# A change to a kernel

A Trainium2 kernel in raw Bass. Each change is traced through the code before it is run; then its result is given, and at the end why.

## The kernel

This version passes the check below. Parts that the changes do not touch are left out, as marked.

~~~python
import concourse.bass as bass
from concourse import mybir
from concourse.alu_op_type import AluOpType as ALU
from contextlib import ExitStack
F32 = mybir.dt.float32
BF16 = mybir.dt.bfloat16
I32 = mybir.dt.int32
ACT = mybir.ActivationFunctionType
AX = mybir.AxisListType
P = 128
KEY_BIAS = 0x10000000
FIELD = 0x1FFF
# ... lines 13 to 56 left out
PLANS = {"first": sort_plan(FIRST_W, True), "second": sort_plan(SECOND_W, True), "route": sort_plan(ROUTE_W, False)}
WIDTHS = {"first": FIRST_W, "second": SECOND_W, "route": ROUTE_W}
TURNS = {net: [s for s in PLANS[net][0] if s[0] == "turn"] for net in PLANS}
def gnn_ffn_kernel(nc, x, src, dst, gnn_W, gnn_b, W_gat, att_src, att_dst, b_gat, ln_gamma, ln_beta,
# ... lines 61 to 64 left out
    EXP, _, HID = W1.shape
    HEADS = att_src.shape[0]
    FEAT = HEADS * EXP
    ROW = FEAT + 2 * HEADS
    DX = D + ROW
    WX = DX + ROW
    NX = DX + 6
    KC = D // P
    FC = HID // P
    NB = -(-N // P)
    NBP = NB + 1
    TAIL = N - (NB - 1) * P
    CHUNKS = 2
    RAW_W = (500, 1101)
    MORE = 64
    C_E = (P * RAW_W[0], P * 1024 + MORE * (RAW_W[1] - 1024))
    C_COUNTED = (C_E[0], P * RAW_W[1])
    C_W = (FIRST_W, SECOND_W)
    assert sum(C_E) == E1
    WIN = 2
# ... lines 85 to 90 left out
    C_WINS = [-(-e // G) for e in C_E]
    C_STEPS = [w + NB - 1 for w in C_WINS]
    WIN_FROM, STEP_FROM = (0, C_WINS[0]), (0, C_STEPS[0])
    WINS, STEPS = sum(C_WINS), sum(C_STEPS)
    halves = lambda n: [(0, n)] if n <= 300 else [(0, n // 2), (n // 2, n)]
    STEP_PARTS = [halves(n) for n in C_STEPS]
# ... lines 97 to 101 left out
    HQ = 10
    DIGITS_FROM, DIGITS_END = 64, 24
    ROUTE_MARKS = 98
    MARKS = NB
    GG = EXP - 1
    CHT = 4
    NCH = NB // CHT
    REST = NB - NCH * CHT
    GW = -(-(E2 + P * MARKS) // (P * GG * NCH))
    HCOLS = E2_W
    TG = (E2 + P * MARKS) // P
    LAST_W = TG - GW * (GG * NCH - 1)
# ... lines 114 to 119 stand in the diff
    ctx = ExitStack()
    with ctx:
        dram = lambda n, s, d=F32: nc.dram_tensor(n, s, d, kind="Internal").ap()
        brow_d = dram("brow_d", (3, WX), BF16)
        keys2_d = dram("keys2_d", (P * ROUTE_W,), I32)
        h_d = dram("h_d", (NBP * P, DX))
        xT_d = dram("xT_d", (P, NBP, KC * P))
        tab_d = dram("tab_d", (P * NBP, ROW))
        y_d = dram("y_d", (NB * P, EXP, D))
        sums_d = dram("sums_d", (P * TG, ROW))
        def sb(name, shape, dt=F32):
            return ctx.enter_context(nc.sbuf_tensor(name, shape, dt))
        def sem(name):
            return ctx.enter_context(nc.semaphore(name))
        BLOCKS = {net: -(-WIDTHS[net] // P) for net in WIDTHS}
        T_W = {net: BLOCKS[net] * P for net in WIDTHS}
        SORT_AREA = max(2 * T_W["route"] + 2 * E2_W + FIRST_W * 2 + 2 * RAW_W[1] + C_STEPS[1] + 2 * HCOLS + STEPS, 11460)
        big = sb("big", [P, NBP * NX + SORT_AREA])
        nodes = big[:, 0:NBP * NX]
        nodes3 = nodes.rearrange("p (n c) -> p n c", c=NX)
        node_stats = nodes3[:, :, DX:NX]
        o = NBP * NX
# ... lines 142 to 148 left out
        edge_rows = big[:, raw_at:raw_at + 2 * FIRST_W + 2 * RAW_W[1]]
        ROWS_AT = (0, 2 * FIRST_W)
        rows_raw, cols_raw = [], []
        for c in range(CHUNKS):
            rows_raw.append(big[:, o:o + RAW_W[c]].bitcast(I32))
            cols_raw.append(big[:, o + (FIRST_W, RAW_W[1])[c]:o + (FIRST_W, RAW_W[1])[c] + RAW_W[c]].bitcast(I32))
            o += 2 * (FIRST_W, RAW_W[1])[c]
        tile_rows = [edge_rows[:, ROWS_AT[c]:ROWS_AT[c] + C_W[c]] for c in range(CHUNKS)]
        tile_cols = [edge_rows[:, ROWS_AT[c] + (FIRST_W, RAW_W[1])[c]:ROWS_AT[c] + (FIRST_W, RAW_W[1])[c] + C_W[c]].bitcast(I32)
                     for c in range(CHUNKS)]
        block_over = big[:, o:o + C_STEPS[1]]
        o += C_STEPS[1]
# ... lines 161 to 164 left out
        assert o <= NBP * NX + SORT_AREA
        area = [NBP * NX]
        def over(*shape):
            size = 1
            for d in shape:
# ... lines 170 to 172 left out
            if len(shape) == 1:
                return columns
            if len(shape) == 2:
                return columns.rearrange("p (a b) -> p a b", a=shape[0])
            return columns.rearrange("p (a b c) -> p a b c", a=shape[0], b=shape[1])
        edge_ring = over(GG, GW, ROW)
        head_row = over(ROW)
        gat_slot = over(GG, GW).bitcast(I32)
        b_first, b_in, b_reset = over(GW), over(GW), over(GW)
        e_blk = over(GW, HEADS)
        m_run = over(GW + 1, HEADS)
        expo = over(GW, 2 * HEADS)
        keep = over(GW, HEADS)
# ... lines 186 to 193 left out
        nsum = over(NB, ROW)
# ... lines 195 to 199 left out
        assert area[0] <= NBP * NX + SORT_AREA
        gathered = sb("gathered", [P, RING, WIN, DX])
        flat = gathered[:, :, :, :].rearrange("p r t c -> p (r t c)")
# ... lines 203 to 211 stand in the diff
        wraw = flat[:, 8 * D + 4 * DX:10 * D + 4 * DX].rearrange("p (k c) -> p k c", k=KC)
        wt = flat[:, 10 * D + 4 * DX:10 * D + 4 * DX + KC * WX].rearrange("p (k c) -> p k c", k=KC)
# ... lines 214 to 217 left out
        ident = sb("ident", [P, P])
        iota_c = sb("iota_c", [P, P])
# ... lines 220 to 222 left out
        bits = sb("bits", [P, 1], I32)
        sign = sb("sign", [P, 1])
# ... lines 225 to 232 stand in the diff
        ring_tab = late[32:33, 0:STEPS].bitcast(I32)
        node_tab = late[64:65, 0:STEPS].bitcast(I32)
# ... lines 235 to 237 left out
        assert 2 * STEPS + LAY_MAX <= CHT * KC * P + NBP * ROW
        xc = late[:, 0:CHT * KC * P].rearrange("p (n c) -> p n c", n=CHT)
        table = late[:, CHT * KC * P:].rearrange("p (n f) -> p n f", f=ROW)
# ... lines 241 to 247 left out
        IDX_W = GW * GG * NCH
        flags = sb("flags", [P, IDX_W + 2 * (TG + 1)])
        edge_idx = flags[:, 0:IDX_W].bitcast(I32)
# ... lines 251 to 256 stand in the diff
        brow = mid[0:1, 1216:1216 + 2 * WX].rearrange("p (a c) -> p a c", a=2)
        brow_parts = late[0:1, 0:3 * WX // 2].bitcast(BF16).rearrange("p (a c) -> p a c", a=3)
# ... lines 259 to 261 left out
        wg = sb("wg", [P, KC, ROW])
# ... lines 263 to 270 left out
        tails_t = step_iota[0:NS, 0:4 * P].rearrange("p (a c) -> p a c", a=4)
# ... lines 272 to 275 left out
        SPILL_PARTS = [(a, min(a + BANK_NODES, NB), at) for a, at in zip(range(0, NB, BANK_NODES), (6, 7, 0))]
        head_node = sb("head_node", [P, 2])
        head_i = sb("head_i", [P, 3], I32)
        ps = ctx.enter_context(nc.psum_tensor("ps", [P, 8 * 512], F32))
        bank = lambda b: ps[:, b * 512:(b + 1) * 512]
        h_banks = [ps[:, b * 512:(b + 2) * 512].rearrange("p (t c) -> p t c", t=2) for b in (2, 6)]
        ps_step = [bank(2 + j)[:, 0:DX] for j in range(PRING)]
# ... lines 283 to 288 stand in the diff
                S[name] = sem(name)
            return S[name]
        raw_in, w_in, w2_in = [s("raw_in0"), s("raw_in1")], s("w_in"), s("w2_in")
# ... lines 292 to 313 left out
        xn2_ready, xn2_turned, xT2_ready = s("xn2_ready"), s("xn2_turned"), s("xT2_ready")
        xT_stored = [s("xT_stored0"), s("xT_stored1")]
        wg_ready, wg_summed = s("wg_ready"), s("wg_summed")
# ... lines 317 to 322 stand in the diff
        head_in, block_steps, block_expo, block_exp, block_summed = (
            s("head_in"), s("block_steps"), s("block_expo"), s("block_exp"), s("block_summed"))
        block_stored = [s(f"block_stored{g}") for g in range(GG)]
# ... lines 326 to 353 left out
        UNITS = NBP // 2
# ... lines 355 to 368 left out
        stat_tiles = lambda gap: range(min(STAT_FIRST + STAT_TILES * gap, NBP), min(STAT_FIRST + STAT_TILES * (gap + 1), NBP))
        NORM_PARTS = X_PARTS
        VAR_GAP = {-(-(NORM_PARTS[m + 1] - STAT_FIRST) // STAT_TILES): m for m in (1, 2)}
        COST = {"low": 1.37, "high": 1.35, "flip": 0.5, "lay": 1.2, "tiles": 5.0, "keys": 4.0, "save": 0.3, "flags": 9.0}
        def place(entries, first, last):
            total = sum(COST.get(entry[0], 0.7) for _, entry in entries)
            where, at, spent = [], first, 0.0
            for net, entry in entries:
                at = max(at, first + int((last - first - 8) * spent / total))
# ... lines 378 to 401 left out
        for at, net, entry in SIDE:
# ... lines 403 to 412 left out
        def upper_halves(net, which):
# ... lines 414 to 416 left out
            rest = max(width - whole - d, 0)
# ... lines 418 to 433 left out
        def _(sp):
# ... lines 435 to 445 left out
            for q, a in enumerate((att_src, att_dst)):
                sp.dma_start(att[:, q, :], a.rearrange("(o h) e -> o (h e)", o=1).to_broadcast([P, FEAT])).then_inc(wg_in, 16)
# ... lines 448 to 451 left out
            for raw, edges in ((rows_raw[1], src), (cols_raw[1], dst)):
                split = C_E[0] + P * 1024
                sp.dma_start(raw[:, 0:1024], edges[C_E[0]:split].rearrange("(p t) -> p t", p=P)).then_inc(raw_in[1], 16)
                sp.dma_start(raw[0:MORE, 1024:RAW_W[1]], edges[split:E1].rearrange("(p t) -> p t", p=MORE)).then_inc(raw_in[1], 16)
# ... lines 456 to 458 left out
            for q, a in enumerate((b_gat, ln_gamma, ln_beta)):
                sp.dma_start(gpar[:, q, :], a.rearrange("(o f) -> o f", o=1).to_broadcast([P, FEAT])).then_inc(w2_in, 16)
# ... lines 461 to 478 left out
            def note_window(i, j):
                sp.wait_ge(rows_in[j], 32 * i + 32)
                sp.sem_inc(landed, 1)
            def free_window(w):
                steps = sp.value_load(free_tab[0:1, bass.ds(w, 1)], min_val=1, max_val=STEPS)
                sp.wait_ge(step_done, steps)
                sp.sem_inc(slot_free, 1)
# ... lines 486 to 509 left out
            sp.dma_start(tab_d.rearrange("(p n) f -> p n f", p=P), table[:, :, :]).then_inc(table_stored, 16)
            def store_xT(u, par):
                sp.wait_ge(xT2_ready, u + 1)
                sp.dma_start(xT_d[:, bass.ds(2 * u, 2), :], xT[:, par, :].rearrange("p (t c) -> p t c", t=2)).then_inc(xT_stored[par], 16)
# ... lines 514 to 519 left out
            def load_chunk(start, tiles):
                sp.dma_start(xc[:, 0:tiles, :], xT_d[:, bass.ds(start, tiles), :]).then_inc(xc_in, 16)
            def expert_outputs(i, start, tiles, next_start, blocks):
                for e in range(EXP):
                    if e == EXP - 1 and next_start is not None:
                        sp.wait_ge(up_done, (i + 1) * EXP * FC)
                        load_chunk(next_start, CHT)
                    sp.wait_ge(y_copied, EXP * i + e + 1)
                    sp.dma_start(y_d[bass.ds(start * P, tiles * P), e, :].rearrange("(n p) c -> p n c", p=P),
                                 yst[:, e % 2, 0:tiles, :]).then_inc(y_stored[e % 2], 16)
                    if blocks and e < GG:
                        k = (i - 1) * GG + e
                        width = LAST_W if next_start is None and e == GG - 1 else GW
                        sp.wait_ge(block_summed, k + 1)
                        sp.dma_start(sums_d.rearrange("(p t) f -> p t f", p=P)[:, bass.ds(k * GW, width), :],
                                     edge_ring[:, e, 0:width, :]).then_inc(block_stored[e], 16)
            load_chunk(NCH * CHT, REST)
            expert_outputs(0, NCH * CHT, REST, 0, False)
            with sp.Fori(1, NCH) as i:
                expert_outputs(i, (i - 1) * CHT, CHT, i * CHT, True)
            expert_outputs(NCH, (NCH - 1) * CHT, CHT, None, True)
            for e in range(2):
                sp.wait_ge(y_stored[e], 16 * (NCH + 1) * EXP // 2)
            def load_final(q, j):
                sp.dma_start(fin_slot[j].rearrange("p t e c -> p t (e c)"),
                             y_d[bass.ds(q * 2 * P, 2 * P), :, :].rearrange("(t p) e c -> p t (e c)", p=P)).then_inc(fin_in[j], 16)
# ... lines 546 to 560 left out
        def _(pool):
            nc.gpsimd.memset(nodes[:, (NB - 1) * NX:NBP * NX], 0.0).then_inc(consts, 1)
            nc.gpsimd.memset(ident[:, :], 0.0).then_inc(consts, 1)
            nc.gpsimd.memset(tri[:, :], 1.0).then_inc(consts, 1)
            pool.wait_ge(consts, 3)
            nc.gpsimd.affine_select(out=ident[:, :], in_=ident[:, :], compare_op=ALU.not_equal, fill=1.0, base=0,
                                    pattern=[[-1, P]], channel_multiplier=1).then_inc(consts, 1)
            nc.gpsimd.affine_select(out=tri[:, :], in_=tri[:, :], compare_op=ALU.is_ge, fill=0.0, base=0,
                                    pattern=[[1, P]], channel_multiplier=-1).then_inc(consts, 1)
            nc.gpsimd.memset(ones[:, :], 1.0).then_inc(consts, 1)
            nc.gpsimd.memset(zero_bf[:, :], 0.0).then_inc(consts, 1)
            nc.gpsimd.iota(iota_i[:, :], [[0, 1]], base=0, channel_multiplier=1).then_inc(consts, 1)
            nc.gpsimd.iota(iota_c[:, :], [[1, P]], base=0, channel_multiplier=0,
# ... lines 574 to 580 stand in the diff
                           allow_small_or_imprecise_dtypes=True).then_inc(consts, 1)
            nc.gpsimd.memset(ones_bf[:, :], 1.0).then_inc(consts, 1)
            def normalise(u):
# ... lines 584 to 606 left out
            for c in range(CHUNKS):
                pool.wait_ge(tiles_ready, c + 1)
                for w in range(C_WINS[c]):
# ... lines 610 to 612 left out
                    for t in range(WIN):
                        at = WIN * w + t
                        nc.gpsimd.indirect_dma_start(
                            gathered[:, n % RING, t, :], None, h_d[:, :],
                            bass.IndirectOffsetOnAxis(ap=tile_cols[c][:, at:at + 1], axis=0)).then_inc(rows_in[n % RING], 16)
            pool.wait_ge(table_stored, 16)
            pool.wait_ge(slot_ready, 1)
            nc.gpsimd.indirect_dma_start(
                head_row, None, tab_d[:, :], bass.IndirectOffsetOnAxis(ap=head_i[:, 0:1], axis=0)).then_inc(head_in, 16)
            def gather_block(i, g, width, first):
                pool.wait_ge(slot_ready, GG * i + g + 2)
                if not first:
                    pool.wait_ge(block_stored[g], 16 * i)
                pool.sem_inc(gathers_begun, 1)
                for q in range(width):
                    nc.gpsimd.indirect_dma_start(
# ... lines 629 to 640 stand in the diff
            for m in range(2):
                for n in range(NODE_PARTS[m], NODE_PARTS[m + 1]):
                    nc.gpsimd.indirect_dma_start(
                        nsum[:, n, :], None, sums_d[:, :],
                        bass.IndirectOffsetOnAxis(ap=end_idx[:, n:n + 1], axis=0)).then_inc(node_sums_in[m], 16)
        @block.scalar
        def _(act):
            turns_done = [0]
            def turn_copies(net, cur, way):
# ... lines 650 to 652 left out
                if net == "first":
                    nc.scalar.activation(to[:, 0:256], bank(0)[:, 0:256], ACT.Copy).then_inc(turn_copied, 1)
                    return
                nc.scalar.activation(to[:, 0:512], bank(0), ACT.Copy)
                act.wait_ge(turned, 2 * turns_done[0])
                nc.scalar.activation(to[:, 512:1024], bank(1), ACT.Copy)
                left = WIDTHS[net] - 1024
                if way == "F":
                    nc.scalar.activation(to[:, 1024:1024 + left], bank(7)[:, 0:left], ACT.Copy).then_inc(turn_copied, 1)
                else:
                    nc.scalar.activation(to[0:left, 1024:1152], bank(7)[0:left, 0:P], ACT.Copy).then_inc(turn_copied, 1)
            steps_seen = [0]
            def shade(net, turned_before, which):
# ... lines 666 to 670 left out
                for to, frm in upper_halves(net, which):
                    last = nc.scalar.activation(to, frm, ACT.Copy)
                last.then_inc(shaded, 1)
            def count_signs(q):
                c, b = divmod(q, NBP)
                if q == 0 or q == NBP:
# ... lines 677 to 680 left out
                nc.scalar.activation(junk[:, 0:RAW_W[c]], rows_raw[c], ACT.Sign, bias=thr[:, b:b + 1],
# ... lines 682 to 686 left out
            def copy_xT(u):
# ... lines 688 to 690 left out
                nc.scalar.activation(xT[:, u % 2, :], bank(4 + u % 2), ACT.Copy).then_inc(xT_ready, 1)
            def copy_h(u):
# ... lines 693 to 697 left out
                nc.scalar.activation(hst[:, par, :, :], h_banks[par][:, :, 0:DX], ACT.Copy).then_inc(h_copied, 1)
# ... lines 699 to 709 left out
            nc.scalar.activation(wt[:, :, DX:WX], wg[:, :, :], ACT.Copy).then_inc(wt_copied, 1)
# ... lines 711 to 736 left out
            def rows_of_step(k):
# ... lines 738 to 741 left out
                if starts_load(k):
                    n = load_count(k)
                    rows_at[:] = nc.values_load_multi_w_load_instructions(
                        row_tab[0:1, k:k + n], engines=(mybir.EngineType.Activation,), min_val=0, max_val=ROWS_AT[1] + C_W[1] - WIN,
                        skip_runtime_bounds_check_because="the table holds clamped columns")[1]
                nc.scalar.activation(step_rows[:, k % ROWS_RING, :], edge_rows[:, bass.ds(rows_at[k - load_start(k)], WIN)], ACT.Copy).then_inc(rows_ready, 1)
            def digit(q):
                if q >= HQ:
                    act.wait_ge(digit_done, q + 1 - HQ)
                nc.scalar.activation(oh_hi[:, q % HQ, :], digit_axis[:, 0:64], ACT.Sign, bias=dig_hi[:, q:q + 1])
                nc.scalar.activation(oh_lo[:, q % HQ, :], digit_axis[:, :], ACT.Sign, bias=dig_lo[:, q:q + 1]).then_inc(digit_ready, 1)
# ... lines 753 to 758 left out
            for k in range(STEPS):
# ... lines 760 to 770 left out
                if RING <= k < RING + NBP:
                    count_signs(NBP + k - RING)
            act.wait_ge(var_ready, 1)
            nc.scalar.activation(std[:, :], mv[:, :, 1], ACT.Sqrt).then_inc(std_ready, 1)
            def copy_xT2(u, par, first):
# ... lines 776 to 778 left out
                nc.scalar.activation(xT[:, par, :], bank(4 + par), ACT.Copy).then_inc(xT2_ready, 1)
            for par in range(2):
                copy_xT2(par, par, True)
            with act.Fori(1, UNITS // 2) as i:
# ... lines 783 to 789 stand in the diff
                        if not (first and e < 2):
# ... lines 791 to 796 stand in the diff
                    nc.scalar.activation(yst[:, e % 2, 0:tiles, :].rearrange("p n c -> p (n c)"),
                                         ps[:, 1024:1024 + tiles * D], ACT.Copy).then_inc(y_copied, 1)
                    if blocks and e < GG:
# ... lines 800 to 807 stand in the diff
                part = slice(NODE_PARTS[m], NODE_PARTS[m + 1])
                act.wait_ge(share_expo, m + 1)
                nc.scalar.activation(shares[:, :, part, :], shares[:, :, part, :], ACT.Exp).then_inc(share_exp, 1)
# ... lines 811 to 815 left out
                for k in (range(EARLY_TILES), range(EARLY_TILES, len(PE_TILES)))[m]:
                    if k >= DIAGS:
                        act.wait_ge(fin_mul, k - DIAGS + 1)
                    for e in range(EXP):
                        last = nc.scalar.activation(diags[:, k % DIAGS, e, :], ident[:, :], ACT.Copy, scale=gate[:, e, PE_TILES[k]:PE_TILES[k] + 1])
                    last.then_inc(diag_ready, 1)
        @block.tensor
        def _(pe):
            pe.wait_ge(consts, 4)
            pe.wait_ge(w_in, 48)
            for k in range(KC):
                for m in range(KC):
                    last = nc.tensor.transpose(bank(7)[:, (k * KC + m) * P:(k * KC + m + 1) * P],
                                               wraw[:, m, k * P:(k + 1) * P], ident[:, :])
# ... lines 830 to 832 left out
            for m in range(KC):
                last = nc.tensor.matmul(bank(6)[:, 0:ROW], ones[:, :], wg[:, m, :], start=(m == 0), stop=(m == KC - 1))
            last.then_inc(wg_summed, 1)
            pe.wait_ge(wg_ready, 2)
            for k in range(KC):
                for m in range(KC):
                    nc.tensor.matmul(bank(6)[:, k * ROW:(k + 1) * ROW], wraw[:, m, k * P:(k + 1) * P], wg[:, m, :],
                                     start=(m == 0), stop=(m == KC - 1))
            for m in range(KC):
                last = nc.tensor.matmul(bank(6)[0:1, KC * ROW:(KC + 1) * ROW], bcol[:, m:m + 1], wg[:, m, :], start=(m == 0), stop=(m == KC - 1))
            last.then_inc(wt_turned, 1)
            pe.wait_ge(wt_copied, 1)
            def turn_x(u, par, ready, turned_x, first, until):
# ... lines 846 to 848 left out
                for t in range(2 * KC):
                    last = nc.tensor.transpose(bank(4 + par)[:, t * P:(t + 1) * P], xn[:, par, t * P:(t + 1) * P], ident[:, :])
                last.then_inc(turned_x, 1)
            def multiply_h(u, par, first):
# ... lines 853 to 855 left out
                for t in range(2):
                    o = h_banks[par][:, t, 0:WX]
                    for k in range(KC):
                        at = (t * KC + k) * P
# ... lines 860 to 863 left out
            def turn(net, cur, way, lay=None):
# ... lines 865 to 869 left out
                width, blocks = WIDTHS[net], BLOCKS[net]
                order = [0, 1, 2, 3] if net == "first" else [0, 1, 2, 3, 8, 4, 5, 6, 7]
                first = 2 if net == "first" else 4
                for n, b in enumerate(order):
# ... lines 874 to 876 left out
                    rows = min(P, width - b * P)
# ... lines 878 to 883 left out
            def lay_steps(c, n):
# ... lines 885 to 892 left out
                if stage == 0:
                    pe.wait_ge(sums_ready, (c + 1) * NBP)
                    nc.tensor.matmul(tab[0:NB, 0:1], signsum[:, c, 0:NB], ones[:, 0:1], start=True, stop=True)
                    nc.tensor.matmul(tab[0:NB, 1:2], signsum[:, c, 1:NBP], ones[:, 0:1], start=True, stop=True).then_inc(count_done, 1)
# ... lines 897 to 919 left out
            def step(k):
# ... lines 921 to 928 left out
                for t in range(WIN):
                    last = nc.tensor.matmul(ps_step[k % PRING], onehot[:, k % RING, t, :], flat[:, bass.ds(slot + t * DX, DX)],
                                            start=(t == 0), stop=(t == WIN - 1))
                last.then_inc(step_done, 1)
            def digit(q):
                pe.wait_ge(digit_ready, q + 1)
                nc.tensor.matmul(ps_hist, oh_lo[:, q % HQ, :], oh_hi[:, q % HQ, :], start=False, stop=False).then_inc(digit_done, 1)
# ... lines 936 to 949 left out
            turn_x(1, 1, xn2_ready, xn2_turned, True, None)
            with pe.Fori(1, UNITS // 2) as i:
# ... lines 952 to 958 stand in the diff
                    for f in range(FC):
                        if not (first and e == 0 and f < 2):
                            pe.wait_ge(act_done, (i * EXP + e) * FC + f - 1)
                        for k in range(KC):
# ... lines 963 to 968 stand in the diff
                    for n in range(tiles):
                        y = ps[:, 1024 + n * D:1024 + (n + 1) * D]
                        for f in range(FC):
# ... lines 972 to 980 stand in the diff
            last.then_inc(tails_turned, 1)
            pe.wait_ge(runs_ready, 1)
            nc.tensor.transpose(bank(5)[:, 0:NS], run_s[:, 0:P], ident[0:NS, 0:NS])
            nc.tensor.transpose(bank(5)[:, NS:2 * NS], run_m[:, 0:P], ident[0:NS, 0:NS]).then_inc(runs_turned, 1)
            pe.wait_ge(spill_ready, 1)
            for a, b, at in SPILL_PARTS:
                last = nc.tensor.matmul(bank(at)[:, 0:(b - a) * NC], spill_lo, spill_hi[:, a:b, :].rearrange("p n f -> p (n f)"),
# ... lines 988 to 990 left out
            for k, n in enumerate(PE_TILES):
# ... lines 992 to 996 left out
                for e in range(EXP):
                    last = nc.tensor.matmul(bank(k % HELD)[:, 0:D], diags[:, k % DIAGS, e, :], fin_slot[q % FR][:, t, e, :],
# ... lines 999 to 1001 left out
        def _(dve):
            V = nc.vector
            n = [0]
            def done(ins):
                n[0] += 1
                ins.then_inc(vec, 1)
                dve.wait_ge(vec, n[0])
            turns_done, shades = [0], [0]
            def shaded_step(net, which):
# ... lines 1011 to 1015 left out
                for hi, thi in upper_halves(net, (kind, 1 - cur, d)):
                    at = frm[:, 0:T_W[net] if kind == "low" else width // (2 * d) * 2 * d]
                    if len(thi.shape) == 3:
                        whole = at.shape[1]
                        lo = at.rearrange("p (b s d) -> p b s d", s=2, d=d)[:, :, 0, :]
                        tlo = to[:, 0:whole].rearrange("p (b s d) -> p b s d", s=2, d=d)[:, :, 0, :]
                    else:
                        whole = at.shape[1]
                        lo, tlo = frm[:, whole:whole + thi.shape[1]], to[:, whole:whole + thi.shape[1]]
# ... lines 1025 to 1076 left out
            def turn_begin():
                dve.sem_inc(sort_ready, 1)
# ... lines 1079 to 1085 left out
            def layer_stats():
                dve.wait_ge(stats_in, C_STEPS[1] + 1)
# ... lines 1088 to 1091 left out
                dve.sem_inc(var_ready, 1)
# ... lines 1093 to 1098 left out
            V.memset(rows_raw[1][MORE:P, 1024:RAW_W[1]], 0x3FFF).then_inc(consts, 1)
# ... lines 1100 to 1118 left out
            def chunk_tiles(c):
                net = ("first", "second")[c]
                at = PLANS[net][1]
# ... lines 1122 to 1127 left out
                dve.sem_inc(tiles_ready, 1)
            def lay_steps(c, n):
# ... lines 1130 to 1137 left out
                if stage == 0:
# ... lines 1139 to 1148 left out
                    dve.sem_inc(steps_ready, 1)
                    done(V.tensor_scalar(split_all[0:NB, :], ones[0:NB, :], small[0:NB, 5:6], None, ALU.mult))
                elif stage == 1:
                    done(V.tensor_copy(small[0:NB, 4:5], tab[0:NB, 2:3]))
                    done(V.tensor_scalar(block_over[0:NB, 0:C_STEPS[c]], step_iota[0:NB, 0:C_STEPS[c]], small[0:NB, 4:5], None, ALU.is_ge))
                    dve.sem_inc(steps_ready, 1)
                elif stage == 2:
                    V.tensor_scalar(block_base[:, k], tab[:, 0:b - a], float(P), None, ALU.mult)
                    done(V.tensor_scalar(node_tab[:, k], tab[64:65, 0:b - a], float(NX), None, ALU.mult))
                    dve.sem_inc(steps_ready, 1)
                elif stage == 3:
# ... lines 1160 to 1170 left out
                    dve.sem_inc(steps_ready, 1)
                else:
# ... lines 1173 to 1178 left out
                    dve.sem_inc(steps_ready, 1)
                    if b == C_WINS[c]:
                        dve.sem_inc(tab_ready, 1)
# ... lines 1182 to 1224 left out
            for at, which in enumerate(FIRST_STEPS):
                if at == 16:
                    dve.wait_ge(x_in[0], 16)
                    done(tile_stats(range(STAT_FIRST)))
                    for b in range(STAT_FIRST):
                        last = V.bn_aggr(mv[:, b, :], stats[:, b, :])
                    done(last)
                    variances(0)
                if at == 20:
                    attention_weights()
                if at == 23:
                    centre_weights()
                if at == 24:
# ... lines 1238 to 1251 left out
            V.tensor_scalar(last_row[:, :], ones[:, :], ident[:, P - 1:P], None, ALU.mult)
            V.tensor_scalar_add(digit_axis[:, :], iota_c[:, :], 0.5).then_inc(digits_in, 1)
# ... lines 1254 to 1265 left out
            def route_flags():
# ... lines 1267 to 1271 left out
                V.tensor_copy(head_node[:, :], head_i[:, 1:3])
                V.tensor_scalar_min(head_i[:, 0:1], head_i[:, 0:1], N - 1)
                done(V.tensor_scalar_min(edge_idx[:, 0:TG], edge_idx[:, 0:TG], N - 1))
# ... lines 1275 to 1280 stand in the diff
                V.tensor_copy(inside[:, :], key2)
                done(V.tensor_scalar(starts[:, :], key2, -1.0, 1.0, ALU.mult, ALU.add))
            def spread(k):
# ... lines 1284 to 1286 left out
                V.scalar_tensor_tensor(out=onehot[:, k % RING, :, :], in0=ps_iota.unsqueeze(1).to_broadcast([P, WIN, P]),
                                       scalar=block_base[:, k:k + 1],
                                       in1=step_rows[:, k % ROWS_RING, :].unsqueeze(2).to_broadcast([P, WIN, P]),
                                       op0=ALU.add, op1=ALU.is_equal).then_inc(onehot_ready, 1)
            nodes_at, last_col = [None], [None]
            def block_stats(k):
                dve.wait_ge(step_added, k + 1)
                V.bn_stats(nodes[:, bass.ds(last_col[0] + DX, 6)], nodes[:, bass.ds(last_col[0], D)]).then_inc(stats_in, 1)
            def add_step(k):
# ... lines 1296 to 1298 left out
                if starts_load(k):
                    n = load_count(k)
                    nodes_at[:] = nc.values_load_multi_w_load_instructions(
                        node_tab[0:1, k:k + n], engines=(mybir.EngineType.DVE,), min_val=0, max_val=NB * NX,
                        skip_runtime_bounds_check_because="a step's block is one of the NBP blocks")[1]
# ... lines 1304 to 1306 left out
                V.tensor_tensor(nodes[:, bass.ds(col, DX)], nodes[:, bass.ds(col, DX)], ps_step[k % PRING], ALU.add).then_inc(step_added, 1)
                last_col[0] = col
            def over_features(a):
                return a.unsqueeze(2).to_broadcast([P, NBP, ROW])
            own = nodes3[:, :, D:DX]
            dve.wait_ge(h_copied, UNITS)
            done(V.tensor_copy(ps_iota, iota_c[:, :]))
            V.bn_stats(node_stats[:, NB, :], nodes3[:, NB, 0:D]).then_inc(stats_in, 1)
            done(V.tensor_tensor(own, own, over_features(std[:, :]), ALU.mult))
            for k in range(STEPS):
                for net, entry in DVE_AT[k]:
# ... lines 1318 to 1324 left out
                    elif kind == "tiles":
                        chunk_tiles(1)
                    elif kind == "keys":
# ... lines 1328 to 1332 left out
                        dve.sem_inc(sort_stepped, 1)
                    elif kind == "save":
                        dve.sem_inc(keys2_ready, 1)
                    elif kind == "flags":
                        route_flags()
                    elif kind == "flip":
                        sort_step(net, entry)
                        dve.sem_inc(sort_stepped, 1)
                    else:
                        shaded_step(net, entry)
                        if FOLLOWED[net, id(entry)]:
                            dve.sem_inc(sort_stepped, 1)
# ... lines 1345 to 1356 left out
            V.tensor_tensor(table[:, :, :], own, over_features(rstd[:, :]), ALU.mult).then_inc(table_ready, 1)
            dve.sem_inc(slot_ready, 1)
            for g in range(GG):
                V.tensor_copy(gat_slot[:, g, :], edge_idx[:, g * GW:(g + 1) * GW]).then_inc(slot_ready, 1)
# ... lines 1361 to 1366 left out
            def normalise(u, par, first):
                if not first:
                    dve.wait_ge(xn2_turned, u - 1)
                for t in range(2):
                    last = V.tensor_scalar(xn[:, par, t * D:(t + 1) * D], nodes[:, bass.ds((2 * u + t) * NX, D)],
                                           mv[:, bass.ds(2 * u + t, 1), 0:1].rearrange("p a b -> p (a b)"),
                                           rstd[:, bass.ds(2 * u + t, 1)], ALU.subtract, ALU.mult)
# ... lines 1374 to 1376 left out
            with dve.Fori(1, UNITS // 2) as i:
# ... lines 1378 to 1386 left out
            V.tensor_reduce(small[:, 0:1], starts[:, 0:TG], axis=AX.X, op=ALU.max)
            done(V.tensor_reduce(small[:, 1:2], starts[:, 1:TG + 1], axis=AX.X, op=ALU.max))
# ... lines 1389 to 1393 left out
            V.tensor_scalar(spill_lo, iota_c[:, :], head_node[:, 1:2], None, ALU.is_equal)
# ... lines 1395 to 1400 left out
            V.memset(run_s[:, 0:1], 0.0)
            dve.wait_ge(head_in, 16)
            done(V.tensor_copy(carry_dst, head_row[:, FEAT + HEADS:ROW]))
# ... lines 1404 to 1410 stand in the diff
                scores, exps, kept = e_blk[:, 0:width, :], expo[:, 0:width, :], keep[:, 0:width, :]
                waits = [0]
                def after(ins):
                    waits[0] += 1
# ... lines 1415 to 1421 stand in the diff
                V.tensor_scalar(reset, starts[:, bass.ds(k * GW, width)], NEG, None, ALU.mult)
                after(V.tensor_copy(going, inside[:, bass.ds(k * GW, width)]))
                after(V.tensor_tensor(rows[:, :, FEAT + HEADS:ROW], rows[:, :, FEAT + HEADS:ROW], over_heads(first), ALU.mult))
                for h in range(HEADS):
                    last = V.tensor_tensor_scan(scores[:, :, h], going, rows[:, :, FEAT + HEADS + h], carry_dst[:, h:h + 1], ALU.mult, ALU.add)
                after(last)
                after(V.tensor_copy(carry_dst, scores[:, width - 1, :]))
                after(V.tensor_tensor(scores, scores, rows[:, :, FEAT:FEAT + HEADS], ALU.add))
                after(V.scalar_tensor_tensor(out=scores, in0=scores, scalar=0.2, in1=scores, op0=ALU.mult, op1=ALU.max))
                for h in range(HEADS):
                    last = V.tensor_tensor_scan(m_run[:, 1:width + 1, h], reset, scores[:, :, h], m_run[:, 0, h:h + 1], ALU.add, ALU.max)
                after(last)
                V.tensor_tensor(exps[:, :, 0:HEADS], scores, m_run[:, 1:width + 1, :], ALU.subtract)
                V.tensor_tensor(exps[:, :, HEADS:2 * HEADS], m_run[:, 0:width, :], m_run[:, 1:width + 1, :], ALU.subtract).then_inc(block_expo, 1)
                dve.wait_ge(block_exp, k + 1)
                V.tensor_copy(rows[:, :, NS:ROW], m_run[:, 1:width + 1, :])
                V.tensor_copy(m_run[:, 0, :], m_run[:, width, :])
                for h in range(HEADS):
                    V.tensor_tensor(rows[:, :, h * EXP:(h + 1) * EXP], rows[:, :, h * EXP:(h + 1) * EXP],
                                    exps[:, :, h].unsqueeze(2).to_broadcast([P, width, EXP]), ALU.mult)
                V.tensor_copy(rows[:, :, FEAT:NS], exps[:, :, 0:HEADS])
                after(V.scalar_tensor_tensor(out=kept, in0=exps[:, :, HEADS:2 * HEADS], scalar=1.0, in1=over_heads(going),
                                             op0=ALU.min, op1=ALU.mult))
                for f in range(NS):
                    head = f // EXP if f < FEAT else f - FEAT
                    last = V.tensor_tensor_scan(rows[:, :, f], kept[:, :, head], rows[:, :, f], carry_sum[:, f:f + 1], ALU.mult, ALU.add)
# ... lines 1448 to 1459 stand in the diff
                V.tensor_copy(tails[:, 1, h * EXP:(h + 1) * EXP], m_run[:, 0, h:h + 1].to_broadcast([P, EXP]))
            V.tensor_copy(tails[:, 1, FEAT:NS], m_run[:, 0, :]).then_inc(tails_ready, 1)
            dve.wait_ge(tails_turned, 1)
            done(V.tensor_copy(tails_t[:, :, :].rearrange("p a c -> p (a c)"), bank(4)[0:NS, :]))
# ... lines 1464 to 1471 left out
            V.tensor_scalar(row_vals[:, 0:NS], bank(5)[:, 0:NS], small[:, 4:5], None, ALU.mult)
            V.tensor_scalar(row_vals[:, NS:NS + HEADS], bank(5)[:, NS + FEAT:2 * NS], small[:, 4:5], None, ALU.mult)
            done(V.tensor_copy(row_vals[:, NS + HEADS:NC], small[:, 4:5]))
            V.scalar_tensor_tensor(out=spill_hi, in0=iota_c[:, 0:NB].unsqueeze(2).to_broadcast([P, NB, NC]), scalar=head_node[:, 0:1],
                                   in1=row_vals.unsqueeze(1).to_broadcast([P, NB, NC]),
                                   op0=ALU.is_equal, op1=ALU.mult).then_inc(spill_ready, 1)
            dve.wait_ge(spill_done, 1)
            for a, b, at in SPILL_PARTS:
                last = V.tensor_copy(carried[:, a:b, :].rearrange("p n f -> p (n f)"), bank(at)[:, 0:(b - a) * NC])
            done(last)
            done(V.tensor_scalar(den[:, :, 0], carried[:, :, NC - 1], -1.0, -NEG, ALU.add, ALU.mult))
            done(V.tensor_tensor(m_carried, carried[:, :, NS:NS + HEADS], den[:, :, 0].unsqueeze(2).to_broadcast([P, NB, HEADS]), ALU.add))
            def gates(m):
# ... lines 1485 to 1490 left out
                points, places, pick = score[:, :, part], rank[:, :, part], chosen[:, :, part]
# ... lines 1492 to 1494 left out
                over_n = lambda a: a.unsqueeze(1).to_broadcast([P, count, FEAT])
                over_f = lambda a: a.unsqueeze(2).to_broadcast([P, count, FEAT])
                over_e = lambda a: a.unsqueeze(2).to_broadcast([P, count, EXP])
                dve.wait_ge(node_sums_in[m], 16 * count)
                done(V.tensor_tensor(maxima, sums[:, :, NS:ROW], over_max, ALU.max))
                V.tensor_tensor(share[:, 0, :, :], sums[:, :, NS:ROW], maxima, ALU.subtract)
# ... lines 1501 to 1554 left out
            def add_product(k):
                x1 = nodes3[:, PE_TILES[k], 0:D]
                dve.wait_ge(fin_mul, k + 1)
                V.tensor_tensor(x1, x1, bank(k % HELD)[:, 0:D], ALU.add).then_inc(fin_step, 1)
# ... lines 1559 to 1561 left out
            dve.sem_inc(gates_ready, 1)
# ... lines 1563 to 1565 left out
            dve.sem_inc(gates_ready, 1)
# ... lines 1567 to 1587 left out
def kernel(**inputs):
# ... lines 1589 to 1598 left out
    shape = inputs["x"].shape
# ... lines 1600 to 1603 left out
~~~

## The check

Each version is built for the chip and then run in the instruction-level simulator with its race detector on. The run must end, and the outputs must be finite and agree with the reference within bounds. A version can fail by a data race, a semaphore race, a deadlock, NaN or inf, wrong values, a read of memory that it has not written, or a refusal by the build. The simulator fills memory that was never written with NaN and refuses most reads of bytes that still belong to an earlier tile.

## Change 1, to the kernel above

~~~diff
--- before.py
+++ after.py
@@ -114,6 +114,8 @@
     block_width = lambda i, g: LAST_W if i == NCH - 1 and g == GG - 1 else GW
     assert (E2 + P * MARKS) % P == 0 and 0 < LAST_W <= GW
     BLOCK_WAITS = 9
+    PICKS = 4
+    PREPS = GG * NCH - 2
     NODE_PARTS = (0, 16, NB)
     NS = FEAT + HEADS
     NC = NS + HEADS + 1
@@ -203,9 +205,16 @@
         hidden = flat[:, 0:2 * FC * CHT * P].rearrange("p (s f c) -> p s f c", s=2, f=FC)
         mid = sb("mid", [P, RING * WIN * P])
         onehot = mid[:, :].rearrange("p (r t c) -> p r t c", r=RING, t=WIN)
-        junk = sb("junk", [P, RAW_W[1]], BF16)
+        scratch = sb("scratch", [P, 64 * HQ // 2 + P * HQ // 2 + (RAW_W[1] + 1) // 2])
+        oh_hi = scratch[:, 0:64 * HQ // 2].bitcast(BF16).rearrange("p (q c) -> p q c", q=HQ)
+        oh_lo = scratch[:, 64 * HQ // 2:(64 + P) * HQ // 2].bitcast(BF16).rearrange("p (q c) -> p q c", q=HQ)
+        junk = scratch[:, (64 + P) * HQ // 2:].bitcast(BF16)[:, 0:RAW_W[1]]
+        products = scratch[:, 0:NBP * ROW].rearrange("p (n f) -> p n f", f=ROW)
+        picked_rows = scratch[:, NBP * ROW:NBP * ROW + PICKS * ROW].rearrange("p (m f) -> p m f", f=ROW)
         yst = mid[:, :].rearrange("p (s n c) -> p s n c", s=2, n=CHT)
-        step_iota = sb("step_iota", [P, C_STEPS[1]])
+        step_iota = sb("step_iota", [P, max(C_STEPS[1], 2 * PICKS * P, 4 * P)])
+        low_hot = step_iota[:, 0:PICKS * P].rearrange("p (m c) -> p m c", m=PICKS)
+        low_hot_t = step_iota[:, PICKS * P:2 * PICKS * P].rearrange("p (m c) -> p m c", m=PICKS)
         xn = flat[:, 0:4 * D].rearrange("p (u c) -> p u c", u=2)
         xT = flat[:, 4 * D:8 * D].rearrange("p (u c) -> p u c", u=2)
         hst = flat[:, 8 * D:8 * D + 4 * DX].rearrange("p (u t c) -> p u t c", u=2, t=2)
@@ -225,8 +234,6 @@
         thr = sb("thr", [P, NBP])
         signsum = sb("signsum", [P, CHUNKS, NBP])
         zero_bf = sb("zero_bf", [P, P], BF16)
-        oh_hi = sb("oh_hi", [P, HQ, 64], BF16)
-        oh_lo = sb("oh_lo", [P, HQ, P], BF16)
         digit_axis = sb("digit_axis", [P, P])
         late = sb("late", [P, CHT * KC * P + NBP * ROW])
         wait_tab = late[0:1, 0:STEPS].bitcast(I32)
@@ -251,6 +258,11 @@
         starts = flags[:, IDX_W:IDX_W + TG + 1]
         inside = flags[:, IDX_W + TG + 1:IDX_W + 2 * (TG + 1)]
         stats = sb("stats", [P, NBP, 6])
+        pick_at = stats[:, :, :].rearrange("p n s -> p (n s)")
+        LISTED = GG * NCH - 1
+        low_of = pick_at[:, 0:LISTED * PICKS]
+        high_of = pick_at[:, LISTED * PICKS:2 * LISTED * PICKS]
+        listed = lambda a: a[:, 0:LISTED * GW].rearrange("p (b q) -> p b q", q=GW)[:, :, GW - PICKS:GW]
         mv = sb("mv", [P, NBP, 2])
         std = sb("std", [P, NBP])
         rstd = sb("rstd", [P, NBP])
@@ -283,6 +295,7 @@
         ps_hist = bank(6)[:, 0:64]
         ps_iota = bank(5)[:, 0:P]
         ps_tab = [bank(1), bank(7)]
+        ps_pick = ps[:, 4 * 512:4 * 512 + NBP * ROW]
         S = {}
         def s(name):
             if name not in S:
@@ -317,6 +330,8 @@
         table_ready, table_stored, ends_ready = s("table_ready"), s("table_stored"), s("ends_ready")
         slot_ready, gathers_begun = s("slot_ready"), s("gathers_begun")
         gat_in = [s(f"gat_in{g}") for g in range(GG)]
+        low_ready, low_turned, low_copied = s("low_ready"), s("low_turned"), s("low_copied")
+        rows_picked, rows_masked, rows_chosen = s("rows_picked"), s("rows_masked"), s("rows_chosen")
         xc_in, up_done, act_done, down_done, y_copied = (s("xc_in"), s("up_done"), s("act_done"),
                                                          s("down_done"), s("y_copied"))
         y_stored = [s("y_stored0"), s("y_stored1")]
@@ -574,7 +589,7 @@
                            allow_small_or_imprecise_dtypes=True).then_inc(consts, 1)
             nc.gpsimd.iota(thr[:, :], [[-P, NBP]], base=0, channel_multiplier=0,
                            allow_small_or_imprecise_dtypes=True).then_inc(consts, 1)
-            nc.gpsimd.iota(step_iota[:, :], [[1, C_STEPS[1]]], base=0, channel_multiplier=0,
+            nc.gpsimd.iota(step_iota[:, 0:C_STEPS[1]], [[1, C_STEPS[1]]], base=0, channel_multiplier=0,
                            allow_small_or_imprecise_dtypes=True).then_inc(consts, 1)
             nc.gpsimd.iota(mark_iota[:, :], [[1, ROUTE_MARKS]], base=0, channel_multiplier=ROUTE_MARKS).then_inc(consts, 1)
             nc.gpsimd.iota(node_iota[:, :], [[P, 64]], base=0, channel_multiplier=1,
@@ -629,12 +644,12 @@
                         edge_ring[:, g, q, :], None, tab_d[:, :],
                         bass.IndirectOffsetOnAxis(ap=gat_slot[:, g, q:q + 1], axis=0)).then_inc(gat_in[g], 16)
             for g in range(GG):
-                gather_block(0, g, GW, True)
+                gather_block(0, g, GW - PICKS if g else GW, True)
             with pool.Fori(1, NCH - 1) as i:
                 for g in range(GG):
-                    gather_block(i, g, GW, False)
+                    gather_block(i, g, GW - PICKS, False)
             for g in range(GG):
-                gather_block(NCH - 1, g, block_width(NCH - 1, g), False)
+                gather_block(NCH - 1, g, GW - PICKS if g < GG - 1 else LAST_W, False)
             for g in range(GG):
                 pool.wait_ge(block_stored[g], 16 * NCH)
             pool.wait_ge(ends_ready, 1)
@@ -783,7 +798,7 @@
                 for par in range(2):
                     copy_xT2(2 * i + par, par, False)
             copy_xT2(UNITS - 1, 0, False)
-            def expert_chunk(i, tiles, first, blocks):
+            def expert_chunk(i, tiles, first, blocks, picks=()):
                 for e in range(EXP):
                     for f in range(FC):
                         act.wait_ge(up_done, (i * EXP + e) * FC + f + 1)
@@ -791,6 +806,10 @@
                             act.wait_ge(down_done, i * EXP + e - 1)
                         nc.scalar.activation(hidden[:, e % 2, f, 0:tiles * P], bank(f % 2)[:, 0:tiles * P], ACT.Gelu,
                                              bias=b1s[:, e, f:f + 1]).then_inc(act_done, 1)
+                    if e in picks:
+                        act.wait_ge(low_turned, (i - 1) * GG + e + 1)
+                        nc.scalar.activation(low_hot_t, bank(7)[:, 0:PICKS * P].rearrange("p (m c) -> p m c", m=PICKS),
+                                             ACT.Copy).then_inc(low_copied, 1)
                     act.wait_ge(down_done, i * EXP + e + 1)
                     if not (first and e < 2):
                         act.wait_ge(y_stored[e % 2], 16 * (2 * i + e // 2))
@@ -800,8 +819,9 @@
                         act.wait_ge(block_expo, (i - 1) * GG + e + 1)
                         nc.scalar.activation(expo, expo, ACT.Exp).then_inc(block_exp, 1)
             expert_chunk(0, REST, True, False)
-            with act.Fori(1, NCH + 1) as i:
-                expert_chunk(i, CHT, False, True)
+            with act.Fori(1, NCH) as i:
+                expert_chunk(i, CHT, False, True, range(GG))
+            expert_chunk(NCH, CHT, False, True, range(1))
             act.wait_ge(run_expo, 1)
             nc.scalar.activation(run_e[:, :, :], run_e[:, :, :], ACT.Exp).then_inc(run_exp, 1)
             for m in range(2):
@@ -952,7 +972,14 @@
                 for par in range(2):
                     turn_x(2 * i + par, par, xn2_ready, xn2_turned, False, xT2_ready)
             turn_x(UNITS - 1, 0, xn2_ready, xn2_turned, False, xT2_ready)
-            def expert_chunk(i, tiles, first):
+            def pick(j, m):
+                pe.wait_ge(rows_chosen, j * PICKS + m + 1)
+                flat_table = table.rearrange("p n f -> p (n f)")
+                for a in range(0, NBP * ROW, 512):
+                    b = min(a + 512, NBP * ROW)
+                    last = nc.tensor.matmul(ps_pick[:, a:b], low_hot_t[:, m, :], flat_table[:, a:b], start=True, stop=True)
+                last.then_inc(rows_picked, 1)
+            def expert_chunk(i, tiles, first, picks=(), rest=()):
                 T = tiles * P
                 pe.wait_ge(xc_in, 16 * i + 16)
                 for e in range(EXP):
@@ -963,6 +990,15 @@
                             last = nc.tensor.matmul(bank(f % 2)[:, 0:T], w1s[:, e, k, f * P:(f + 1) * P],
                                                     xc[:, 0:tiles, k * P:(k + 1) * P], start=(k == 0), stop=(k == KC - 1))
                         last.then_inc(up_done, 1)
+                    j = (i - 1) * GG + e
+                    if e in rest:
+                        for m in range(1, PICKS):
+                            pick(j - 1, m)
+                    if e in picks:
+                        pe.wait_ge(low_ready, j + 1)
+                        for m in range(PICKS):
+                            last = nc.tensor.transpose(bank(7)[:, m * P:(m + 1) * P], low_hot[:, m, :], ident[:, :])
+                        last.then_inc(low_turned, 1)
                     pe.wait_ge(act_done, (i * EXP + e + 1) * FC)
                     if not (first and e == 0):
                         pe.wait_ge(y_copied, i * EXP + e)
@@ -972,9 +1008,14 @@
                             nc.tensor.matmul(y, hidden[:, e % 2, f, n * P:(n + 1) * P], w2s[:, e, f, :], start=(f == 0), stop=False)
                         last = nc.tensor.matmul(y, ones[0:1, :], b2s[0:1, e, :], start=False, stop=True)
                     last.then_inc(down_done, 1)
+                    if e in picks:
+                        pe.wait_ge(low_copied, j + 1)
+                        pick(j, 0)
             expert_chunk(0, REST, True)
-            with pe.Fori(1, NCH + 1) as i:
-                expert_chunk(i, CHT, False)
+            expert_chunk(1, CHT, False, range(GG), range(1, GG))
+            with pe.Fori(2, NCH) as i:
+                expert_chunk(i, CHT, False, range(GG), range(GG))
+            expert_chunk(NCH, CHT, False, range(1), range(2))
             pe.wait_ge(tails_ready, 1)
             for q in range(4):
                 last = nc.tensor.transpose(bank(4)[0:NS, q * P:(q + 1) * P], tails[:, q, :], ident[:, :])
@@ -1275,6 +1316,9 @@
                 for at, low in ((head_i[:, 0:1], head_i[:, 1:2]), (edge_idx[:, 0:TG], starts[:, 0:TG].bitcast(I32))):
                     done(V.tensor_scalar(low, at, P - 1, None, ALU.bitwise_and))
                     done(V.tensor_scalar(at, at, LOW_BITS, None, ALU.logical_shift_right))
+                    if low.shape[1] > 1:
+                        for where, index in ((low_of, low), (high_of, at)):
+                            done(V.tensor_copy(where.rearrange("p (b m) -> p b m", m=PICKS), listed(index)))
                     done(V.scalar_tensor_tensor(out=at, in0=low, scalar=float(NBP), in1=at, op0=ALU.mult, op1=ALU.add))
                 V.memset(edge_idx[:, TG:], 0)
                 done(V.tensor_scalar(key2, key2, 13, 1, ALU.logical_shift_right, ALU.bitwise_and))
@@ -1404,7 +1448,7 @@
             for e in range(EXP - 1):
                 last = V.memset(upper[:, e, e + 1:], 1.0)
             done(last)
-            def router_block(i, g, more, width=GW):
+            def router_block(i, g, more, width=GW, picked=True, prepares=True):
                 k = i * GG + g
                 over_heads = lambda a: a.unsqueeze(2).to_broadcast([P, width, HEADS])
                 first, reset, going = b_first[:, 0:width], b_reset[:, 0:width], b_in[:, 0:width]
@@ -1415,7 +1459,14 @@
                     ins.then_inc(block_steps, 1)
                     dve.wait_ge(block_steps, k * BLOCK_WAITS + waits[0])
                 rows = edge_ring[:, g, 0:width, :]
-                dve.wait_ge(gat_in[g], i * (16 * GW) + 16 * width)
+                if prepares:
+                    for m in range(PICKS):
+                        last = V.tensor_scalar(low_hot[:, m, :], iota_c[:, :], low_of[:, bass.ds((k + 1) * PICKS + m, 1)], None, ALU.is_equal)
+                    last.then_inc(low_ready, 1)
+                dve.wait_ge(gat_in[g], i * (16 * (GW - PICKS)) + 16 * (width - PICKS if picked else width))
+                if picked:
+                    dve.wait_ge(rows_chosen, k * PICKS + 1)
+                    V.tensor_copy(rows[:, GW - PICKS:GW, :], picked_rows)
                 if more:
                     V.tensor_copy(gat_slot[:, g, :], edge_idx[:, bass.ds((k + GG) * GW, GW)]).then_inc(slot_ready, 1)
                 V.tensor_copy(first, starts[:, bass.ds(k * GW, width)])
@@ -1448,12 +1499,26 @@
                 after(last)
                 V.tensor_copy(carry_sum, rows[:, width - 1, 0:NS]).then_inc(block_summed, 1)
                 assert waits[0] == BLOCK_WAITS
+                if prepares:
+                    for m in range(PICKS):
+                        at = k * PICKS + m
+                        dve.wait_ge(rows_picked, at + 1)
+                        dve.wait_ge(rows_chosen, at + 1)
+                        V.scalar_tensor_tensor(out=products, in0=iota_c[:, 0:NBP].unsqueeze(2).to_broadcast([P, NBP, ROW]),
+                                               scalar=high_of[:, bass.ds((k + 1) * PICKS + m, 1)],
+                                               in1=ps_pick.rearrange("p (n f) -> p n f", f=ROW),
+                                               op0=ALU.is_equal, op1=ALU.mult).then_inc(rows_masked, 1)
+                        dve.wait_ge(rows_masked, at + 1)
+                        V.tensor_reduce(picked_rows[:, m, :], products.rearrange("p n f -> p f n"), axis=AX.X, op=ALU.add).then_inc(rows_chosen, 1)
             dve.wait_ge(table_stored, 16)
-            with dve.Fori(0, NCH - 1) as i:
+            dve.sem_inc(rows_chosen, 1)
+            for g in range(GG):
+                router_block(0, g, True, GW, g > 0)
+            with dve.Fori(1, NCH - 1) as i:
                 for g in range(GG):
                     router_block(i, g, True)
             for g in range(GG):
-                router_block(NCH - 1, g, False, block_width(NCH - 1, g))
+                router_block(NCH - 1, g, False, block_width(NCH - 1, g), g < GG - 1, g == 0)
             dve.wait_ge(block_summed, GG * NCH)
             V.tensor_copy(tails[:, 0, :], carry_sum)
             for h in range(HEADS):
~~~

### Trace

1. Diff in order.
- Constants PICKS = 4 and PREPS are new.
- `oh_hi`, `oh_lo` and `junk` move into a new `scratch`, which also carries `products` and `picked_rows`.
- `step_iota` grows to hold `low_hot` and `low_hot_t`.
- `low_of` and `high_of` lie over `stats`.
- `ps_pick` starts at PSUM bank 4.
- Six semaphores are new.
- The iota into `step_iota` is narrowed.
- Pool gathers `GW - PICKS` columns for most blocks.
- ACT copies the transposed one-hot out of bank 7.
- PE gains the transposes and `pick`, and its loop is peeled.
- `route_flags` fills `low_of` and `high_of`.
- `router_block` gains preparation, a copy of picked rows, a new `gat_in` threshold and mask/reduce steps. Its first trip is peeled.

2. Sizes. `16 * (NCH + 1) * EXP // 2` and `16 * (2 * i + e // 2)` fit EXP = 4, so GG = 3. The values of N and ATT HEADS are left out. With NB = 57, NBP = 58 and ROW = 24 taken as an example, `scratch` has 320 + 640 + 551 = 1511 words, and products plus picked rows need 1392 + 96 = 1488. The lists need 2 × 41 × 4 = 328 of the 348 words in `stats`. The three replaced buffers held 6042 bytes and `scratch` holds 6044. `step_iota` grows by under 2 KiB. The total cannot be formed from the printed lines.

3. PSUM. In that example `ps_pick` covers columns 2048 to 3440, which is banks 4, 5 and part of 6. The chunks 0:512, 512:1024 and 1024:1392 each stay in one bank. Bank 7 holds four 128-wide transposes, and y stays in banks 2 and 3. Could ACT's `copy_xT2` still be reading bank 4 or 5 at the first `pick`? PE has passed `act_done` from expert chunks, which ACT issues after those copies on its strict FIFO. Ordered.

4. Is the selection algebra right? `low_hot[p, m, c]` is 1 where c equals low(p), and its transpose is the stationary operand. `low_hot_t.T @ table` therefore gives table[low(p), n, f]. The mask `iota == high` and the sum over n pick table[low, high]. The gather index is `low * NBP + high` into the `(p n)` layout, the same row. `listed` takes the last 4 positions of every block, after the clamp to N - 1 and before `at` is overwritten by the combination. The values agree. The second operand of the mask instruction is its only PSUM tensor input, which is legal for VectorE.

5. PE numbering. For chunk 1, j = 0, 1, 2, with `pick(j, 0)` after each. `rest = range(1, GG)` issues j = 0 at e = 1 and j = 1 at e = 2. The remaining picks for j = 2 come in chunk 2 at e = 0, where j - 1 = 2. In a middle chunk the same holds. In the last chunk (NCH = 14 in the example of step 2) e = 0 gives j = 39 and finishes 38, and e = 1 finishes 39. In that example DVE prepares for k = 0 to 39. The two counts match.

6. Handshake. `rows_chosen` starts at 1. `pick(j, m)` waits for 4j + m + 1, so the previous reduce, and hence the previous reading of `ps_pick`, is complete. DVE waits for `rows_picked` at + 1 before the mask, and for `rows_masked` before the reduce. Block k waits for `rows_chosen` 4k + 1, which is 1 plus 4k reduces. `low_hot` is rewritten only after DVE has seen picks that follow its transposes. `low_hot_t` is rewritten after `low_turned`, whose transposes follow the older picks on PE. These hold.

7. Deadlock? PE at j = 0 needs `low_ready` 1, which DVE gives at the top of block 0 without waiting for PE. ACT at e needs `low_turned`, then `block_expo`, which DVE gives before it waits for `rows_picked`. PE reaches picks 1..3 in a later expert's up phase, whose activations follow `block_exp` in ACT order. No cycle shows.

8. `gat_in`, slot by slot. Pool's first trip is `gather_block(0, g, GW - PICKS if g else GW, True)`. Slot 0 is gathered full, giving 16·GW, while slots 1 and 2 give 16·(GW - 4). Each later trip adds 16·(GW - 4), except the last trip of slot 2, which adds 16·LAST_W.
DVE waits with `dve.wait_ge(gat_in[g], i * (16 * (GW - PICKS)) + 16 * (width - PICKS if picked else width))`.
- g = 1, i = 1: produced 32·(GW - 4), awaited 32·(GW - 4). Equal.
- g = 2, last: produced 16·(GW - 4)·(NCH - 1) + 16·LAST_W, awaited the same.
- g = 0, i = 0: produced 16·GW, awaited 16·GW, since picked is False.
- g = 0, i = 1: produced 16·GW + 16·(GW - 4) = 32·GW - 64, awaited 32·GW - 128.
The last one is 64 short, i.e. four gathers.

9. Does the shortfall stay? For g = 0, i = 5, produced is 96·GW - 320 and awaited is 96·GW - 384, again 64 short. The last trip is the same. From the second lap on, every slot-0 wait can pass while four indirect DMAs of that block are in flight.

10. Does some other wait cover those four? After the short wait DVE waits for `rows_chosen` (DVE's own reduces behind PE picks), then `block_steps` and `block_exp` (ACT). None follows Pool's gathers of this lap. `pool.sem_inc(gathers_begun, 1)` comes before the gathers and signals nothing about their landing. `block_stored` is awaited by Pool, ahead of them. Nothing orders them.

11. What is touched? Right after the wait, `V.tensor_copy(gat_slot[:, g, :], ...)` overwrites the offsets that the outstanding gathers read. Then `rows[:, :, FEAT + HEADS:ROW]` is read and rewritten while those gathers may still write `edge_ring[:, 0, q, :]`. The Trainium skill's page on DMA states that only the full increment means that the data has landed, and that DMAs through one queue are not ordered in completion. So this is an unordered access to SBUF in both places.

12. The copy into `rows[:, GW - PICKS:GW, :]` itself: could the previous lap's store still read there? Even the short wait needs some gather of this lap, and Pool issues those after `block_stored[g]` 16·i, so the store is over. Safe.

13. Left-out lines could reuse the table part of `late` or `stats` later; the printed text does not settle it.

14. Weighing: the slot-0 wait of trip i = 1 lacks 64 counts, and DVE's accesses to `gat_slot` and `edge_ring` are ordered against four gathers by nothing. That is present on every schedule as a missing order. The short threshold can also be met by different gathers' increments, so a semaphore-race report is the near alternative. Wrong values would need late landing. The forecast is a data race at the first slot-0 block of the second lap.

Verdict before the run: it fails with a data race (chance of passing: 4 in 100).

### Result

The version failed with a semaphore race.

~~~text
SemaphoreRace: DVE (I-80593) waits for semaphore $172 gat_in0 >= 832, which can be met by Pool (I-6779) (incremented it to 496), Pool (I-6782) (incremented it to 512), Pool (I-6785) (incremented it to 528), Pool (I-6788) (incremented it to 544), Pool (I-6791) (incremented it to 560), Pool (I-6794) (incremented it to 576), Pool (I-6797) (incremented it to 592), Pool (I-6800) (incremented it to 608), Pool (I-6803) (incremented it to 624), Pool (I-6806) (incremented it to 640), Pool (I-6809) (incremented it to 656), Pool (I-6812) (incremented it to 672), Pool (I-6815) (incremented it to 688), Pool (I-6818) (incremented it to 704), Pool (I-6821) (incremented it to 720), Pool (I-6824) (incremented it to 736), Pool (I-6827) (incremented it to 752), Pool (I-6830) (incremented it to 768), Pool (I-6833) (incremented it to 784), Pool (I-6836) (incremented it to 800), Pool (I-6839) (incremented it 
~~~

## Trying a fix

Step 8 found it: `gat_in0 >= 832` is its 32·GW - 128 with GW = 30, while the second lap starts from 480, as its first increment to 496 shows, and ends at 896. The message is cut. Only slot 0's wait must carry the 64 counts.

~~~diff
--- before.py
+++ after.py
@@ -1464,5 +1464,5 @@
                         last = V.tensor_scalar(low_hot[:, m, :], iota_c[:, :], low_of[:, bass.ds((k + 1) * PICKS + m, 1)], None, ALU.is_equal)
                     last.then_inc(low_ready, 1)
-                dve.wait_ge(gat_in[g], i * (16 * (GW - PICKS)) + 16 * (width - PICKS if picked else width))
+                dve.wait_ge(gat_in[g], i * (16 * (GW - PICKS)) + 16 * (width - PICKS if picked and g > 0 else width))
                 if picked:
                     dve.wait_ge(rows_chosen, k * PICKS + 1)
~~~

Slot 0 now awaits 480 + 416·i, exactly what its full first lap and the shorter later laps produce; slots 1 and 2 keep their equal counts. The next lap's gathers wait for `slot_ready`, raised after this wait, so no uncounted increment can meet it, and no wait exceeds its supply. The remaining risk is a fault hidden behind this one: the overlays on `scratch` and `stats`, or the pick handshake, whose printed order holds. Chance of passing: 86 in 100.

The patched version passed the check.

The run confirms that the corrected slot-0 threshold cures the fault and that no other fault shows in the simulator; the patched version was not run on a chip. Every wait on `gat_in` now asks for all that Pool posts to that slot up to and including its lap, and no order beyond that is added. The picks, the shorter gathers and the overlays all stay, so nothing of the change is given up. Slots 1 and 2 needed no mending.

## Why change 1 failed

A wait for at least a count races when an increment outside that count can help to meet it in place of one that it counted, and is ordered neither after the wait nor after the increments it counted. The indirect DMAs of one lap give no such order: the DMA page of the Trainium skill takes only the full count as proof that all the data has landed.

Before the change every lap gathered `GW` columns, except the last lap of slot `GG - 1`, whose gathers and wait both took `LAST_W`, so each threshold equalled the total. On a chip DVE could also rewrite `gat_slot` and use `edge_ring` rows while four gathers are outstanding.

The trace in hindsight. Steps 8 to 11 reached the cause. Step 14 went wrong in its weighing: it forecast a data race from the accesses to `gat_slot` and `edge_ring`, and left "a semaphore-race report" as "the near alternative".

It did not ask which of the two is met first. The gathers of a lap are unordered and their total lies above the threshold, and here, as the message shows, the wait was already ambiguous when DVE reached it, before `V.tensor_copy(rows[:, GW - PICKS:GW, :], picked_rows)` or any later access. Step 8 had the terms for this, and the order of waiting before accessing in `router_block` settles it.

Step 4's "every block" is too wide: `LISTED = GG * NCH - 1` leaves out the last block, whose `LAST_W` columns Pool gathers in full. Step 11's "Right after the wait" is loose: the wait on `rows_chosen` and the copy of `picked_rows` come between, though neither orders the gathers. The pass of the patched version agrees with the handshake in step 6 and the matching pick counts in step 5.

To carry over. When a change alters how many increments any lap posts to a semaphore, recount the running total against each threshold. A wait is a semaphore race in itself when increments that it does not count can help to meet it in place of counted ones, and are ordered neither after it nor after the increments that it counts, whether or not a data race follows.
